# A change to a kernel

A Trainium2 kernel in raw Bass. Each change is traced through the code before it is run; then its result is given, and at the end why.

## The inputs

From the reference program:

~~~python
kernel_name = 'mk_macaron_d4_jaxref_r8_2a4abe'
~~~

The reference program's inputs, by name, type and shape:

~~~text
L0_attn_w: float32 [16, 256, 128]
L0_attn_Wq: float32 [128, 128]
L0_attn_Wk: float32 [128, 128]
L0_attn_Wv: float32 [128, 128]
L0_attn_Wr: float32 [128, 128]
L0_attn_u_bias: float32 [16, 8]
L0_attn_v_bias: float32 [16, 8]
L0_ffn_bn_gamma: float32 [128]
L0_ffn_bn_beta: float32 [128]
L0_ffn_w_q: float32 [2048, 128]
L0_ffn_keys_p: float32 [8, 32, 2, 128]
L0_ffn_down: float32 [8192, 128]
L0_ffn_up: float32 [8192, 128]
L1_attn_W_qkv: float32 [384, 128]
L1_attn_W_o: float32 [128, 128]
L1_ffn_wqkv: float32 [2, 128, 1536]
L1_ffn_q_scale: float32 [2, 64]
L1_ffn_k_scale: float32 [2, 64]
L1_ffn_wo: float32 [2, 512, 128]
L1_ffn_ln_g: float32 [2, 128]
L1_ffn_ln_b: float32 [2, 128]
L1_ffn_w1: float32 [2, 128, 682]
L1_ffn_b1: float32 [2, 682]
L1_ffn_w2: float32 [2, 341, 128]
L1_ffn_b2: float32 [2, 128]
L2_attn_W_q: float32 [128, 128]
L2_attn_W_k: float32 [128, 128]
L2_attn_W_v: float32 [128, 128]
L2_attn_b_q: float32 [128]
L2_attn_b_k: float32 [128]
L2_attn_b_v: float32 [128]
L2_ffn_router_w: float32 [128, 64]
L2_ffn_gate_w: float32 [64, 128, 64]
L2_ffn_up_w: float32 [64, 128, 64]
L2_ffn_down_w: float32 [64, 64, 128]
L2_ffn_shared_gate_w: float32 [128, 64]
L2_ffn_shared_up_w: float32 [128, 64]
L2_ffn_shared_down_w: float32 [64, 128]
L3_attn_latent_queries: float32 [1, 64, 16, 8]
L3_attn_W_k: float32 [128, 128]
L3_attn_W_v: float32 [128, 128]
L3_attn_W_g: float32 [1024, 128]
L3_attn_W_p: float32 [128, 128]
L3_ffn_w_gate: int32 [384, 128]
L3_ffn_w_up: int32 [384, 128]
L3_ffn_w_down: int32 [128, 384]
~~~

## The kernel

This version passes the check below. Parts that the changes do not touch are left out, as marked.

~~~python
from contextlib import ExitStack
import numpy as np
import concourse.bass as bass
from concourse import mybir
F32 = mybir.dt.float32
I32 = mybir.dt.int32
U32 = mybir.dt.uint32
ALU = mybir.AluOpType
ACT = mybir.ActivationFunctionType
AX = mybir.AxisListType.X
ds = bass.ds
P = 128
D = 128
NB = 16
L = 256
T = NB * L
AHEAD = 2 * L
NT = T // P
BLK = 512
NBLK = T // BLK
# ... lines 21 to 26 left out
    def sb(self, name, shape, dt=F32):
        return self.ctx.enter_context(self.nc.sbuf_tensor(f"{self.tag}_{name}", shape, dt))
# ... lines 29 to 40 left out
def constants():
# ... lines 42 to 76 left out
    for c in range(64):
        m = c % 32
        sign = -1 if c < 32 else 1
        sc = base[m] ** power
        t[:, 0, 0, c], t[:, 0, 1, c] = np.cos(j * inv[m]) * sc * 8.0, np.cos(j * inv[m]) / sc
# ... lines 82 to 89 stand in the diff
    out["latent_mask"] = np.concatenate([m, m], 0).astype(f)
    own = np.zeros((P, 2, 32), f)
    for k in range(2):
# ... lines 93 to 104 stand in the diff
    return out
def load(eng, dst, src, sem):
    return eng.dma_start(dst, src, allow_slow_non_contiguous=True).then_inc(sem, 16)
QUARTER = NT // 4
def enter_stream(nc, x, X, ident):
    with Phase(nc, "enter") as ph:
        raw = ph.sb("raw", [P, NT, D])
        turned = ph.ps("turned", [P, NBLK, BLK])
        loaded = [ph.sem(f"loaded{q}") for q in range(4)]
        turned_up = ph.sem("turned_up")
        rows = x.rearrange("b (u p) c -> p (b u) c", p=P)
# ... lines 116 to 138 left out
def leave_stream(nc, X, out, ident):
    with Phase(nc, "leave") as ph:
        rows = ph.sb("rows", [P, NT, D])
        turned = ph.ps("turned", [P, NBLK, BLK])
# ... lines 143 to 171 left out
def layer_norm(nc, tag, X, XN, ones_mean, eps, learned=None):
    with Phase(nc, tag) as ph:
# ... lines 174 to 176 left out
        at = [slice(s * BLK, (s + 1) * BLK) for s in range(NBLK)]
# ... lines 178 to 180 left out
            loaded, zeroed, upper, lower, scaled = (ph.sem(n) for n in ("loaded", "zeroed", "upper", "lower", "scaled"))
        src = hs if learned else X
# ... lines 183 to 250 left out
def full_attention(nc, tag, R, XN, A, W, ident):
    scale = D ** -0.5
    with Phase(nc, tag) as ph:
        qT, kT = ph.sb("qT", [P, 2, L]), ph.sb("kT", [P, 2, L])
        V = ph.sb("V", [P, 3, 2, D])
        E = ph.sb("E", [P, 2, 2, L])
# ... lines 257 to 259 left out
        bias, bq = ph.sb("bias", [P, 3]), ph.sb("bq", [P, 1])
        PJ, VP = ph.ps("PJ", [P, 2, 512]), ph.ps("VP", [P, 512])
# ... lines 262 to 265 left out
        sm = {n: ph.sem(n) for n in names}
        with nc.Block() as block:
# ... lines 268 to 274 left out
            def _(pe):
# ... lines 276 to 295 left out
                def turn(b):
                    pe.wait_ge(sm["shared"], 2 * b + 2)
                    if b >= 2:
                        pe.wait_ge(sm["turned_copied"], b - 1)
                    for t in range(2):
                        for c in range(2):
                            o = pe.transpose(TU[:, b % 2, c, t, :], E[:, b % 2, t, c * P:(c + 1) * P], ident[:, :])
                    o.then_inc(sm["turned"], 1)
# ... lines 304 to 322 left out
            def _(act):
# ... lines 324 to 341 left out
                def copy(b):
                    act.wait_ge(sm["turned"], b + 1)
                    if b >= 2:
                        act.wait_ge(sm["valued"], b - 1)
                    act.activation(ET[:, b % 2, :, :, :], TU[:, b % 2, :, :, :], ACT.Copy).then_inc(sm["turned_copied"], 1)
# ... lines 347 to 394 left out
def strip_attention(nc, tag, kind, R, XN, A, W, ident, shifted=None):
    rel = kind == "rel"
    NH, HD, G, WIN = 16, 8, 8, 384
    NW = 3 if rel else 2
    BF = mybir.dt.bfloat16
    scale = HD ** -0.5
    BEGIN, TAIL, PAIRS = G - 1, G - 1, NB * G
    NT = 1 if rel else 2
    blocks = [(0, 0), (1, 0), (0, 1), (1, 1)] if rel else [(0, 0), (1, 0), (1, 1)]
    keys = (lambda t: L) if rel else (lambda t: P * (t + 1))
    with Phase(nc, tag) as ph:
# ... lines 406 to 408 left out
        whole, rest1, rest2 = (ph.sb(n, [P, NW, L]) for n in ("whole", "rest1", "rest2"))
        part = ph.sb("part", [P, 2, 3, NW, L], BF)
# ... lines 411 to 421 left out
        if rel:
            ub, vb = ph.sb("ub", [P, 1]), ph.sb("vb", [P, 1])
            wr, emb = ph.sb("wr", [P, P]), ph.sb("emb", [P, 2 * L])
# ... lines 425 to 438 left out
        sm = {n: ph.sem(n) for n in names}
# ... lines 440 to 447 left out
        def inside(b, n):
            return not isinstance(b, int) or 0 <= n < NB
        def steps(eng, step):
# ... lines 451 to 476 left out
                    sp.sem_inc(sm["passed"], 1)
# ... lines 478 to 514 left out
                        pool.sem_inc(sm["passed"], 1)
# ... lines 516 to 520 left out
                            pool.sem_inc(sm["passed"], 1)
# ... lines 522 to 526 left out
                def split(n, par):
                    if not rel:
                        pool.wait_ge(sm["parts_made"], 2 * n + 2)
                        pool.tensor_tensor(whole[:, :, :], cross[:, 0, :, :], cross[:, 1, :, :], ALU.add).then_inc(sm["prepped"], 1)
                    pool.wait_ge(sm["prepped"], n + 1)
                    if not isinstance(n, int) or n > 1:
                        pool.wait_ge(sm["spread_qk"], G * (n - 1))
                        if rel:
                            pool.wait_ge(sm["spread_v"], G * (n - 1))
                    pool.sem_inc(sm["passed"], 1)
                    in_parts(sm["split"], whole[:, :, :], (rest1[:, :, :], rest2[:, :, :]),
                             [part[:, par, k, :, :] for k in range(3)], 5 * n)
# ... lines 539 to 582 left out
                def turn(b, j, h):
                    if not exists(b, j):
                        return
                    p = 16 * b + j
                    until(pe, sm["exped"], 4 * p + 2 * h + 2)
                    until(pe, sm["et_copied"], 2 * p + h + 1 - NT)
                    for i, (t, c) in enumerate(blocks):
                        o = pe.transpose(TU[:, h % NT, i, :], E[:, j % 2, h, t, c * P:(c + 1) * P], ident[:, :])
                    o.then_inc(sm["turned"], 1)
# ... lines 592 to 788 left out
                        dve.sem_inc(sm["passed"], 1)
# ... lines 790 to 861 left out
    NH, HD, G = 16, 8, 8
    BF = mybir.dt.bfloat16
# ... lines 864 to 873 left out
        whole, rest1, rest2 = (ph.sb(n, [P, 2, L]) for n in ("whole", "rest1", "rest2"))
        part = ph.sb("part", [P, 2, 3, 2, L], BF)
# ... lines 876 to 886 left out
        sm = {n: ph.sem(n) for n in names}
# ... lines 888 to 894 left out
        def inside(b, n):
            return not isinstance(b, int) or 0 <= n < NB
# ... lines 897 to 913 left out
                    sp.sem_inc(sm["passed"], 1)
# ... lines 915 to 922 left out
                    sp.sem_inc(sm["passed"], 1)
# ... lines 924 to 946 left out
                    pool.sem_inc(sm["passed"], 1)
# ... lines 948 to 954 left out
                    pool.sem_inc(sm["passed"], 1)
# ... lines 956 to 958 left out
                            pool.sem_inc(sm["passed"], 1)
                        pool.tensor_copy(part[:, par, k, :, :], rest[:, :, :]).then_inc(sm["split"], 1)
# ... lines 961 to 994 left out
                def turn(b, j, h):
                    if not exists(b, j):
                        return
                    p = 16 * b + j
                    until(pe, sm["exped"], 4 * p + 2 * h + 2)
                    until(pe, sm[f"et_copied{h}"], p)
                    for i, (t, c) in enumerate(blocks):
                        o = pe.transpose(TU[:, h, i, :], E[:, j % 2, h, t, c * P:(c + 1) * P], ident[:, :])
                    o.then_inc(sm["turned"], 1)
# ... lines 1004 to 1111 left out
                        dve.sem_inc(sm["passed"], 1)
# ... lines 1113 to 1155 left out
    BF = mybir.dt.bfloat16
# ... lines 1157 to 1164 left out
        mask, none = ph.sb("mask", [P, 4, P], BF), ph.sb("none", [P, 4, 64], BF)
        back = ph.sb("back", [P, 1])
# ... lines 1167 to 1180 left out
        sm = {n: ph.sem(n) for n in names}
# ... lines 1182 to 1227 left out
                pool.tensor_tensor(twice[:, 0:64], ident[:, 0:64], ident[:, 64:P], ALU.add).then_inc(sm["tables"], 1)
                pool.tensor_tensor(twice[:, 64:P], ident[:, 0:64], ident[:, 64:P], ALU.add).then_inc(sm["tables"], 1)
# ... lines 1230 to 1233 left out
                    pool.tensor_copy(mask[:, g, :], band[:, :]).then_inc(sm["tables"], 1)
                for t in range(2):
                    pool.tensor_tensor(tab[:, t, :, :, :], tab[:, t, :, :, :], qs[:, :, :, :], ALU.mult).then_inc(sm["tables"], 1)
# ... lines 1237 to 1253 left out
                    pool.tensor_tensor(E[u][:, :, :], E[u][:, :, :], share, ALU.mult).then_inc(sm["weighed"], 1)
# ... lines 1255 to 1312 left out
                def turn(bank, at, blocks):
                    if not (isinstance(at, int) and at == 0):
                        pe.wait_ge(sm[f"copied{bank}"], at)
                    for i, block_ in enumerate(blocks):
                        last = pe.transpose(TU[:, bank, i * P:(i + 1) * P], block_, ident[:, :])
                    last.then_inc(sm[f"turned{bank}"], 1)
# ... lines 1319 to 1409 left out
                def copy(bank, at, dst):
                    act.wait_ge(sm[f"turned{bank}"], at + 1)
                    act.activation(dst, TU[:, bank, :].rearrange("p (i c) -> p i c", i=4), ACT.Copy).then_inc(sm[f"copied{bank}"], 1)
# ... lines 1413 to 1489 left out
                def copy(at, dst):
                    dve.wait_ge(sm["turned1"], at + 1)
                    dve.tensor_copy(dst, TU[:, 1, :].rearrange("p (i c) -> p i c", i=4)).then_inc(sm["copied1"], 1)
# ... lines 1493 to 1541 left out
def gated_ffn(nc, tag, kind, R, XN, W, into=None):
    gelu = kind == "gelu"
    HID = 341 if gelu else 384
    NC = 3
    width = [min(P, HID - c * P) for c in range(NC)]
    U = 2
    with Phase(nc, tag) as ph:
        wg, wu = ph.sb("wg", [P, HID]), ph.sb("wu", [P, HID])
        wd = ph.sb("wd", [P, NC, D])
        gate_on, hid = ph.sb("gate_on", [P, 2, BLK]), ph.sb("hid", [P, U, NC, BLK])
        G, UP = ph.ps("G", [P, 2, BLK]), ph.ps("UP", [P, 2, BLK])
        OUT = ph.ps("OUT", [P, U, BLK])
        names = "loaded weights_ready gate_made up_made gated hidden out_made added".split()
        sm = {n: ph.sem(n) for n in names}
# ... lines 1556 to 1582 left out
                def down(s):
                    pe.wait_ge(sm["hidden"], NC * s + NC)
                    if s >= U:
                        pe.wait_ge(sm["added"], s - U + 1)
                    for c in range(NC):
                        last = pe.matmul(OUT[:, s % U, :], wd[0:width[c], c, :], hid[0:width[c], s % U, c, :],
                                         start=c == 0, stop=c == NC - 1)
                    last.then_inc(sm["out_made"], 1)
# ... lines 1591 to 1648 left out
def latent_attention(nc, tag, X, XN, A, W, ident):
    scale = 8 ** -0.5
    NP_ = 8
    with Phase(nc, tag) as ph:
        wk, wkx, wv, wp = (ph.sb(n, [P, P]) for n in ("wk", "wkx", "wv", "wp"))
        wg = ph.sb("wg", [P, 1024])
# ... lines 1655 to 1657 left out
        own = ph.sb("own", [P, 2, 32])
        parts, kr = ph.sb("parts", [P, 2, P]), ph.sb("kr", [P, P])
# ... lines 1660 to 1674 left out
        sm = {n: ph.sem(n) for n in names}
# ... lines 1676 to 1681 left out
        with nc.Block() as block:
# ... lines 1683 to 1713 left out
            def _(pe):
# ... lines 1715 to 1770 left out
                def weigh(b):
# ... lines 1772 to 1781 left out
                    for k in range(2):
                        for c in range(4):
                            i = 2 * c + k
                            o = pe.matmul(ND[32 * c:32 * c + 32, L:2 * L], own[:, k, :], gT[:, i, :], start=k == 0, stop=k == 1,
                                          skip_group_check=True)
# ... lines 1787 to 1884 left out
                        dve.tensor_reduce(gmax[:, t, 8 * q:8 * q + 8], flat(GA[:, q, :]), AX, ALU.max).then_inc(sm["gmaxed"], 1)
# ... lines 1886 to 1942 left out
def product_key_experts(nc, tag, X, XN, A, W, ident, eps, beside=None):
    NH, NK, E = 8, 32, 1024
    U = 2
    RING, SG_RING, W_RING = 8, 2, 4
    with Phase(nc, tag) as ph:
# ... lines 1948 to 1950 left out
        down, up = ph.sb("down", [P, E]), ph.sb("up", [P, 8, P])
# ... lines 1952 to 1966 left out
        OUT, SIM = HT[:, 0, 0:P], HT[:, 1, :]
# ... lines 1968 to 1970 left out
        sm = {n: ph.sem(n) for n in names}
        loads = 16 * 6
        with nc.Block() as block:
# ... lines 1974 to 1983 left out
            def tiles(engine, body):
# ... lines 1985 to 1998 left out
            def _(pe):
# ... lines 2000 to 2007 left out
                def hidden(t):
                    for n in range(8):
                        if n == 4:
                            pe.wait_ge(sm["sim_copied"], t + 1)
                        o = pe.matmul(HT[:, n // 4, n % 4 * P:(n % 4 + 1) * P], down[:, n * P:(n + 1) * P], XN[:, ds(t * P, P)],
                                      start=True, stop=True)
                        if n % 4 == 3:
                            o.then_inc(sm["h_made"], 1)
# ... lines 2016 to 2075 left out
                dve.sem_inc(sm["weighed"], RING)
# ... lines 2077 to 2094 left out
                    dve.sem_inc(sm["passed"], 1)
                    for h in range(NH):
                        dve.max(top[:, h, :], sim[:, slot, 0, h, :])
                    dve.wait_ge(sm["weighed"], NH * tile + RING)
                    dve.sem_inc(sm["passed"], 1)
# ... lines 2100 to 2108 left out
                    dve.sem_inc(sm["passed"], 1)
# ... lines 2110 to 2132 left out
NE, CAP = 64, 64
NPAIR = NE // 2
SUMS = 4
SUM_ROWS = T + P
CLEARS = 16
CLEAR = SUMS * SUM_ROWS * D // P // CLEARS
def routed_experts(nc, tag, X, XN, A, W, ident, rows_dram, sums_dram, sums_cleared):
# ... lines 2140 to 2178 stand in the diff
                sp.wait_ge(sm["none_set"], 1)
                sp.dma_start(rows_dram[T:T + 1, :], none[:, :]).then_inc(sm["none_out"], 16)
                for q in range(2 * G):
                    sp.wait_ge(sm["rows_copied"], q + 1)
                    sp.dma_start(rows_dram[4 * q * P:(4 * q + 4) * P, 0:D].rearrange("(n p) c -> p n c", p=P),
                                 rows[:, 4 * q:4 * q + 4, :]).then_inc(sm["rows_out"], 16)
                for g in range(G):
                    sp.wait_ge(sm["walls"], g + 1)
                    sp.dma_start(rows_dram[K * g * P:(K * g + K) * P, D:D + NE].rearrange("(n p) c -> p n c", p=P),
                                 wts[:, g, :, :]).then_inc(sm["wts_out"], 16)
                sp.wait_ge(sm["none_out"], 16)
                sp.wait_ge(sm["rows_out"], 16 * 2 * G)
                sp.wait_ge(sm["wts_out"], 16 * G)
# ... lines 2192 to 2213 stand in the diff
                        o = pe.matmul(LR[:, g, s * NE:(s + 1) * NE], XN[:, n * P:(n + 1) * P], wr[:, :], start=True, stop=True)
                    o.then_inc(sm["logits"], 1)
                    for q in (2 * g, 2 * g + 1):
                        if q >= 4:
                            pe.wait_ge(sm["rows_copied"], q - 3)
                        for i in range(4):
# ... lines 2220 to 2250 stand in the diff
                    act.wait_ge(sm["logits"], g + 1)
                    act.activation(sc[:, g, :, :], LR[:, g, :].rearrange("p (k e) -> p k e", k=K), ACT.Sigmoid).then_inc(sm["scored"], 1)
                    for q in (2 * g, 2 * g + 1):
                        act.wait_ge(sm["rows_made"], q + 1)
# ... lines 2255 to 2257 left out
            def _(dve):
# ... lines 2259 to 2264 left out
                    dve.sem_inc(sm["passed"], 1)
# ... lines 2266 to 2275 left out
                    dve.tensor_tensor(by_group(masked[:, g, :, :]), by_group(sc[:, g, :, :]), opened, ALU.mult).then_inc(sm["masks"], 1)
                def best(g):
                    dve.wait_ge(sm["masks"], g + 1)
                    dve.sem_inc(sm["passed"], 1)
# ... lines 2280 to 2282 left out
                def leave(g):
                    dve.wait_ge(sm["topped"], g + 1)
                    dve.sem_inc(sm["passed"], 1)
                    for s in range(K):
                        o = dve.match_replace(left[:, g, s, :], top[:, g, s, :], masked[:, g, s, :], -1.0)
# ... lines 2288 to 2294 stand in the diff
                def clip(g):
                    dve.wait_ge(sm["tsums"], g + 1)
                    dve.tensor_scalar(tclip[:, g, :], tsum[:, g, :], 1e-9, None, ALU.max).then_inc(sm["tclips"], 1)
                def invert(g):
                    dve.wait_ge(sm["tclips"], g + 1)
                    dve.reciprocal(tinv[:, g, :], tclip[:, g, :]).then_inc(sm["tinvs"], 1)
# ... lines 2301 to 2311 stand in the diff
                        largest_of_groups(g)
                    for g in both:
                        order_groups(g)
# ... lines 2315 to 2320 left out
                    for g in both:
                        leave(g)
                        add_up(g)
# ... lines 2324 to 2347 stand in the diff
        xg = ph.sb("xg", [P, NPAIR, D + NE])
        wc = ph.sb("wc", [P, NPAIR])
        xT, gt, hm = (ph.sb(n, [P, 2, U, P]) for n in ("xT", "gt", "hm"))
# ... lines 2351 to 2358 stand in the diff
        with nc.Block() as block:
            @block.sync
            def _(sp):
                load(sp, lane[:, :], A["slot_lane"], sm["consts"])
# ... lines 2363 to 2368 stand in the diff
                    pool.sem_inc(sm["passed"], 1)
                    pool.indirect_dma_start(out=xg[:, n, :], out_offset=None, in_=rows_dram[:, :],
                                            in_offset=bass.IndirectOffsetOnAxis(ap=come[:, n:n + 1], axis=0)
# ... lines 2372 to 2376 left out
                    pool.sem_inc(sm["passed"], 1)
# ... lines 2378 to 2383 left out
                for n in range(NPAIR):
                    scatter(n)
                    if n + PQ < NPAIR:
                        gather(n + PQ)
                for p in range(2):
# ... lines 2389 to 2414 stand in the diff
                    for s in range(U):
                        pe.wait_ge(gathered[U * g + s], 16)
                        o = pe.transpose(XT[:, s * P:(s + 1) * P], xg[:, U * g + s, 0:D], ident[:, :])
# ... lines 2418 to 2423 stand in the diff
                        for s in range(U):
                            o = pe.matmul(ps[:, s * P:(s + 1) * P], w[:, U * g + s, :, :].rearrange("p e i -> p (e i)"),
                                          xT[:, g % 2, s, :], start=True, stop=True)
                        o.then_inc(sm[made], 1)
                def down(g):
                    pe.wait_ge(sm["hids"], g + 1)
                    if g >= 2:
                        pe.wait_ge(sm["results"], g - 1)
# ... lines 2432 to 2470 stand in the diff
                        act.wait_ge(sm["ups_made"], g - 1)
                    act.activation(xT[:, g % 2, :, :], XT[:, :].rearrange("p (s c) -> p s c", s=U), ACT.Copy).then_inc(sm["copied"], 1)
                def gate(g):
                    act.wait_ge(sm["gates_made"], g + 1)
# ... lines 2475 to 2519 stand in the diff
                    dve.wait_ge(sm["gated"], g + 1)
                    dve.wait_ge(sm["ups_made"], g + 1)
                    if g >= 2:
                        dve.wait_ge(sm["outs"], g - 1)
                    for e in range(2):
                        half = slice(64 * e, 64 * e + 64)
                        o = dve.tensor_tensor(hm[half, g % 2, :, half], UP[half, :].rearrange("p (s c) -> p s c", s=U)[:, :, half],
                                              gt[half, g % 2, :, half], ALU.mult)
                    o.then_inc(sm["hids"], 1)
                def result(g):
                    for s in range(U):
                        dve.wait_ge(gathered[U * g + s], 16)
                    for e in range(2):
                        half = slice(64 * e, 64 * e + 64)
                        first, step = U * g * (D + NE) + D + 2 * U * g + e, D + NE + 2
                        own = xg[half, :, :].rearrange("p n c -> p (n c)")[:, first:first + (U - 1) * step + 1:step]
# ... lines 2536 to 2541 left out
                            dve.wait_ge(added[p], 16 * 2 * (g - 2))
                    each = wc[:, U * g:U * g + U].rearrange("p (s o) -> p s o", o=1).broadcast_to([P, U, P])
# ... lines 2544 to 2571 stand in the diff
        back = ph.sb("back", [P, R, SUMS, 4, P])
        sgw, suw, sdw = ph.sb("sgw", [P, 64]), ph.sb("suw", [P, 64]), ph.sb("sdw", [64, P])
        gt, hid = ph.sb("gt", [64, 2, BLK]), ph.sb("hid", [64, 2, BLK])
        SG, SU, OUT = ph.ps("SG", [P, 2, 512]), ph.ps("SU", [P, 2, 512]), ph.ps("OUT", [P, 2, 512])
        names = "loaded g_made u_made gated hids out_made used added".split()
        sm = {n: ph.sem(n) for n in names}
        back_in = [ph.sem(f"back_in{r}") for r in range(R)]
        with nc.Block() as block:
# ... lines 2580 to 2621 left out
            def _(dve):
                def hidden(g):
                    dve.wait_ge(sm["gated"], g + 1)
                    dve.wait_ge(sm["u_made"], g + 1)
                    if g >= 2:
                        dve.wait_ge(sm["out_made"], g - 1)
                    dve.tensor_tensor(hid[:, g % 2, :], SU[0:64, g % 2, :], gt[:, g % 2, :], ALU.mult).then_inc(sm["hids"], 1)
# ... lines 2629 to 2635 left out
def build(nc, a, out):
    C = {n[2:]: v for n, v in a.items() if n.startswith("c_")}
    rows_dram = nc.dram_tensor("token_rows", (T + 1, D + NE), F32).ap()
    sums_dram = [nc.dram_tensor(f"expert_sums{n}", (SUMS * SUM_ROWS, D), F32).ap() for n in range(2)]
    sums_cleared = [nc.alloc_semaphore(f"sums_cleared{n}") for n in range(2)]
    shifted_dram = nc.dram_tensor("shifted_rows", (8, 2, P, 768), F32).ap()
    strips_dram = nc.dram_tensor("strip_rows", (2, 8, 16, 8, 2, L), mybir.dt.bfloat16).ap()
    with ExitStack() as ctx:
        def sb(name, shape):
            return ctx.enter_context(nc.sbuf_tensor(name, shape, F32))
        X, XN = sb("X", [P, T]), sb("XN", [P, T + AHEAD])
        nothing = sb("nothing", [P, CLEAR])
        ident, ones_mean, eps = sb("ident", [P, P]), sb("ones_mean", [P, P]), sb("eps", [P, 1])
        with Phase(nc, "common") as ph:
            loaded = ph.sem("loaded")
# ... lines 2651 to 2768 left out
~~~

## The check

Each version is built for the chip and then run in the instruction-level simulator with its race detector on. The run must end, and the outputs must be finite and agree with the reference within bounds. A version can fail by a data race, a semaphore race, a deadlock, NaN or inf, wrong values, a read of memory that it has not written, or a refusal by the build. The simulator fills memory that was never written with NaN and refuses most reads of bytes that still belong to an earlier tile.

## Change 1, to the kernel above

~~~diff
--- before.py
+++ after.py
@@ -82,8 +82,6 @@
         t[:, 1, 0, c], t[:, 1, 1, c] = sign * np.sin(j * inv[m]) * sc * 8.0, sign * np.sin(j * inv[m]) / sc
     out["xpos_rows"] = t.reshape(2, P, 2, 2, 64).transpose(1, 0, 2, 3, 4).astype(f)
     out["block64"] = np.kron(np.eye(2), np.ones((64, 64))).astype(f)
-    out["tri"] = (np.arange(P)[:, None] < np.arange(P)[None, :]).astype(f)
-    out["ones"] = np.ones((P, P), f)
     out["token"] = (np.arange(P, dtype=f)[:, None] + P * np.arange(NT, dtype=f)[None, :]).astype(f)
     lat = np.arange(64)
     m = np.where(lat[None, :] <= lat[:, None], 0.0, -1e30)
@@ -93,12 +91,14 @@
         for s in range(2):
             own[64 * s:64 * s + 64, k, (2 * k + s) * 8:(2 * k + s) * 8 + 8] = 1
     out["own_channels"] = own
-    part = np.zeros((P, NT, 32), f)
-    part[:, :, 0], part[:, :, 1], part[:, :, 2] = np.arange(NT), np.arange(P)[:, None], 1
-    out["token_parts"] = part
-    whole = np.zeros((4, 32, 2), f)
-    whole[:, 0], whole[:, 1], whole[:, 2] = P, 1, -T
-    out["token_whole"] = whole.reshape(P, 2)
+    lanes, tiles = np.arange(P), np.arange(P) % NT
+    finder = np.zeros((P, 2 * P + CAP + 2), f)
+    finder[:, 0:P] = lanes[:, None] <= lanes[None, :]
+    finder[:, P:2 * P] = (lanes[:, None] // NT == lanes[None, :] // NT) & (tiles[:, None] < tiles[None, :])
+    finder[:, 2 * P] = P * (tiles - NT)
+    finder[:, 2 * P + 1] = lanes % CAP + 1
+    finder[:, 2 * P + 2:] = np.arange(CAP)[None, :] + 1
+    out["finder"] = finder
     out["slot_lane"] = np.arange(P, dtype=f)[:, None]
     half = np.arange(P)[:, None] // 64
     out["slot_base"] = (T + (2 * (np.arange(NPAIR)[None, :] % 2) + half) * SUM_ROWS).astype(f)
@@ -2140,39 +2140,38 @@
     BF = mybir.dt.bfloat16
     with Phase(nc, tag) as keep:
         keep.sems.append(sums_cleared)
-        place = keep.sb("place", [P, NT, NE], BF)
-        part, whole = keep.sb("part", [P, NT, 32], BF), keep.sb("whole", [P, 2])
+        sel = keep.sb("sel", [P, NE, NT], BF)
+        finder, steps = keep.sb("finder", [P, 2 * P + CAP + 2]), keep.sb("steps", [P, 2 * P], BF)
+        hot = keep.sb("hot", [P, NE // 4, 4, CAP], BF)
         wg, wu = keep.sb("wg", [P, NPAIR, 2, 64]), keep.sb("wu", [P, NPAIR, 2, 64])
         wd = keep.sb("wd", [P, NPAIR, P])
         weights_in = keep.sem("weights_in")
-        route(nc, tag + "r", XN, A, W, ident, rows_dram, place, part, whole, wg, wu, wd, weights_in)
-        run_experts(nc, tag + "e", A, ident, rows_dram, sums_dram, sums_cleared, place, part, whole, wg, wu, wd, weights_in)
+        route(nc, tag + "r", XN, A, W, ident, rows_dram, sel, finder, steps, hot, wg, wu, wd, weights_in)
+        run_experts(nc, tag + "e", A, ident, rows_dram, sums_dram, sums_cleared, sel, finder, steps, hot, wg, wu, wd, weights_in)
         combine(nc, tag + "c", X, XN, W, ident, sums_dram)
-def route(nc, tag, XN, A, W, ident, rows_dram, place, part, whole, wg, wu, wd, weights_in):
+def route(nc, tag, XN, A, W, ident, rows_dram, sel, finder, steps, hot, wg, wu, wd, weights_in):
     BF = mybir.dt.bfloat16
     G, K = 4, 8
     with Phase(nc, tag) as ph:
         wr = ph.sb("wr", [P, NE])
-        trif, onesf = ph.sb("trif", [P, P]), ph.sb("onesf", [P, P])
-        tri, ones = ph.sb("tri", [P, P], BF), ph.sb("ones", [P, P], BF)
-        parts, none = ph.sb("parts", [P, NT, 32]), ph.sb("none", [1, D + NE])
+        none = ph.sb("none", [1, D + NE])
         rows = ph.sb("rows", [P, NT, D])
         sc, masked, left, wsel, wts = (ph.sb(n, [P, G, K, NE]) for n in ("sc", "masked", "left", "wsel", "wts"))
-        sel = ph.sb("sel", [P, G, K, NE], BF)
         gmax, gtop, gopen, top = (ph.sb(n, [P, G, K, 8]) for n in ("gmax", "gtop", "gopen", "top"))
         tsum, tclip, tinv, share = (ph.sb(n, [P, G, K]) for n in ("tsum", "tclip", "tinv", "share"))
         LR, TR = ph.ps("LR", [P, G, 512]), ph.ps("TR", [P, 4, 512])
-        names = ("loaded parts_in tables part_set none_set none_out logits rows_made scored rows_copied rows_out gmaxed gtopped "
-                 "gopened masks topped lefted selected tsums tclips tinvs shares wsels walls wts_out counted passed").split()
+        names = ("loaded tables none_set none_out logits rows_made scored rows_copied rows_out gmaxed gtopped "
+                 "gopened masks topped lefted selected tsums tclips tinvs shares wsels walls wts_out passed").split()
         sm = {n: ph.sem(n) for n in names}
         def by_group(ap):
             return ap.rearrange("p k (g e) -> p (k g) e", e=8)
+        def chosen(g):
+            return sel[:, :, K * g:K * g + K].rearrange("p e k -> p k e")
         with nc.Block() as block:
             @block.sync
             def _(sp):
-                for dst, src in ((wr, W["router"]), (trif, A["tri"]), (onesf, A["ones"]), (whole, A["token_whole"])):
-                    load(sp, dst[:, :], src, sm["loaded"])
-                load(sp, parts[:, :, :], A["token_parts"], sm["parts_in"])
+                load(sp, wr[:, :], W["router"], sm["loaded"])
+                load(sp, finder[:, :], A["finder"], sm["loaded"])
                 load(sp, wg[:, :, :, :], W["gate"], weights_in)
                 load(sp, wu[:, :, :, :], W["up"], weights_in)
                 load(sp, wd[:, :, :], W["down"], weights_in)
@@ -2192,22 +2191,20 @@
             @block.gpsimd
             def _(pool):
                 pool.memset(none[:, :], 0.0).then_inc(sm["none_set"], 1)
-                pool.wait_ge(sm["loaded"], 64)
-                pool.tensor_copy(tri[:, :], trif[:, :]).then_inc(sm["tables"], 1)
-                pool.tensor_copy(ones[:, :], onesf[:, :]).then_inc(sm["tables"], 1)
-                pool.wait_ge(sm["parts_in"], 16)
-                pool.tensor_copy(part[:, :, :], parts[:, :, :]).then_inc(sm["part_set"], 1)
+                pool.memset(hot[:, :, :, :], 0.0).then_inc(sm["tables"], 1)
+                pool.wait_ge(sm["loaded"], 32)
+                pool.tensor_copy(steps[:, :], finder[:, 0:2 * P]).then_inc(sm["tables"], 1)
                 for g in range(G):
                     pool.wait_ge(sm["selected"], g + 1)
-                    pool.tensor_tensor(wsel[:, g, :, :], sel[:, g, :, :], masked[:, g, :, :], ALU.mult).then_inc(sm["wsels"], 1)
+                    pool.tensor_tensor(wsel[:, g, :, :], chosen(g), masked[:, g, :, :], ALU.mult).then_inc(sm["wsels"], 1)
                     pool.wait_ge(sm["shares"], g + 1)
                     pool.wait_ge(sm["wsels"], g + 1)
                     each = share[:, g, :].rearrange("p (k o) -> p k o", o=1).broadcast_to([P, K, NE])
                     pool.tensor_tensor(wts[:, g, :, :], wsel[:, g, :, :], each, ALU.mult).then_inc(sm["walls"], 1)
-                pool.wait_ge(sm["part_set"], 1)
+                pool.wait_ge(sm["tables"], 2)
             @block.tensor
             def _(pe):
-                pe.wait_ge(sm["loaded"], 64)
+                pe.wait_ge(sm["loaded"], 32)
                 for g in range(G):
                     for s in range(K):
                         n = K * g + s
@@ -2220,31 +2217,6 @@
                             n = 4 * q + i
                             o = pe.transpose(TR[:, q % 4, i * P:(i + 1) * P], XN[:, n * P:(n + 1) * P], ident[:, :])
                         o.then_inc(sm["rows_made"], 1)
-                pe.wait_ge(sm["tables"], 2)
-                def earlier(g, first, last):
-                    for m in range(first, last):
-                        whole_tile = sel[:, m // K, m % K, :].rearrange("p (o e) -> p o e", o=1).broadcast_to([P, K, NE])
-                        pe.matmul(LR[:, g, :], ones[:, :], whole_tile, start=m == 0, stop=False, skip_group_check=True)
-                def inside(g):
-                    pe.matmul(LR[:, g, :], tri[:, :], sel[:, g, :, :], start=g == 0, stop=False, skip_group_check=True)
-                    for s in range(K - 1):
-                        later = sel[:, g, s, :].rearrange("p (o e) -> p o e", o=1).broadcast_to([P, K - 1 - s, NE])
-                        o = pe.matmul(LR[:, g, (s + 1) * NE:], ones[:, :], later, start=False, stop=s == K - 2,
-                                      skip_group_check=True)
-                    o.then_inc(sm["counted"], 1)
-                pe.wait_ge(sm["scored"], G)
-                pe.wait_ge(sm["selected"], 1)
-                inside(0)
-                earlier(1, 0, K)
-                pe.wait_ge(sm["selected"], 2)
-                inside(1)
-                earlier(2, 0, 2 * K)
-                earlier(3, 0, 2 * K)
-                pe.wait_ge(sm["selected"], 3)
-                inside(2)
-                earlier(3, 2 * K, 3 * K)
-                pe.wait_ge(sm["selected"], 4)
-                inside(3)
             @block.scalar
             def _(act):
                 for g in range(G):
@@ -2288,7 +2260,7 @@
                     o.then_inc(sm["lefted"], 1)
                 def select(g):
                     dve.wait_ge(sm["lefted"], g + 1)
-                    dve.tensor_tensor(sel[:, g, :, :], left[:, g, :, :], masked[:, g, :, :], ALU.not_equal).then_inc(sm["selected"], 1)
+                    dve.tensor_tensor(chosen(g), left[:, g, :, :], masked[:, g, :, :], ALU.not_equal).then_inc(sm["selected"], 1)
                 def add_up(g):
                     dve.wait_ge(sm["topped"], g + 1)
                     dve.tensor_reduce(tsum[:, g, :], top[:, g, :, :], AX, ALU.add).then_inc(sm["tsums"], 1)
@@ -2301,11 +2273,6 @@
                 def scale(g):
                     dve.wait_ge(sm["tinvs"], g + 1)
                     dve.tensor_scalar(share[:, g, :], tinv[:, g, :], 2.5, None, ALU.mult).then_inc(sm["shares"], 1)
-                def put(g):
-                    dve.wait_ge(sm["counted"], g + 1)
-                    dve.wait_ge(sm["selected"], g + 1)
-                    dve.scalar_tensor_tensor(place[:, K * g:K * g + K, :].rearrange("p n e -> p (n e)"), LR[:, g, :], 1.0,
-                                             sel[:, g, :, :].rearrange("p k e -> p (k e)"), ALU.add, ALU.mult)
                 for pair in (0, 2):
                     both = (pair, pair + 1)
                     for g in both:
@@ -2324,24 +2291,18 @@
                     for g in both:
                         select(g)
                         clip(g)
-                    if pair == 2:
-                        put(0)
                     for g in both:
                         invert(g)
-                    if pair == 2:
-                        put(1)
                     for g in both:
                         scale(g)
-                put(2)
-                put(3)
-def run_experts(nc, tag, A, ident, rows_dram, sums_dram, sums_cleared, place, part, whole, wg, wu, wd, weights_in):
+def run_experts(nc, tag, A, ident, rows_dram, sums_dram, sums_cleared, sel, finder, steps, hot, wg, wu, wd, weights_in):
     BF = mybir.dt.bfloat16
     NQ, EQ, PQ = 4, NE // 4, NPAIR // 4
-    CG, NC = 4, CAP // 4
-    R, U, GR = 3, 4, NPAIR // 4
+    U, GR, NG = 4, NPAIR // 4, NE // 4
     with Phase(nc, tag) as ph:
-        hot = ph.sb("hot", [P, R, NC, NT, EQ], BF)
-        found = ph.sb("found", [P, 2, EQ, CAP])
+        upto, tally, before = ph.sb("upto", [P, NG, P], BF), ph.sb("tally", [P, NG], BF), ph.sb("before", [P, NG])
+        ahead, within = ph.sb("ahead", [P, 2, 4, CAP]), ph.sb("within", [P, 2, 4, CAP])
+        short, at_lane = ph.sb("short", [P, 2, 4, P - 1], BF), ph.sb("at_lane", [P, NPAIR])
         lane, base = ph.sb("lane", [P, 1]), ph.sb("base", [P, NPAIR])
         slot, spare, row = (ph.sb(n, [P, NPAIR]) for n in ("slot", "spare", "row"))
         come, go = ph.sb("come", [P, NPAIR], I32), ph.sb("go", [P, NPAIR], I32)
@@ -2351,8 +2312,10 @@
         res = ph.sb("res", [P, 3, U, P])
         IN, TOK, XT = ph.ps("IN", [P, 2, 512]), ph.ps("TOK", [P, 512]), ph.ps("XT", [P, 512])
         GT, UP, OUT = ph.ps("GT", [P, 512]), ph.ps("UP", [P, 512]), ph.ps("OUT", [P, 2, 512])
-        names = ("consts cleared hots used kept named slotted spared rowed come_set go_set turned copied gates_made ups_made gated "
-                 "hids outs weighed results passed").split()
+        COUNT = (OUT[:, 0, :], OUT[:, 1, :], GT[:, :], UP[:, :])
+        ahead_of = finder[:, 2 * P + 2:].rearrange("p (o c) -> p o c", o=1).broadcast_to([P, 4, CAP])
+        names = ("consts cleared counted tallied based before_set saved aheads withins hots looked shorts laned slotted spared rowed "
+                 "come_set go_set turned copied gates_made ups_made gated hids outs weighed results passed").split()
         sm = {n: ph.sem(n) for n in names}
         gathered = [ph.sem(f"gathered{n}") for n in range(NPAIR)]
         added = [ph.sem(f"added{n}") for n in range(2)]
@@ -2363,6 +2326,7 @@
                 load(sp, base[:, :], A["slot_base"], sm["consts"])
             @block.gpsimd
             def _(pool):
+                pool.tensor_copy(upto[:, :, P - 1], finder[:, 2 * P:2 * P + 1].broadcast_to([P, NG])).then_inc(sm["cleared"], 1)
                 pool.memset(hm[:, :, :, :], 0.0).then_inc(sm["cleared"], 1)
                 def gather(n):
                     pool.wait_ge(sm["come_set"], n // PQ + 1)
@@ -2389,26 +2353,24 @@
                     pool.wait_ge(added[p], 16 * (NPAIR // 2))
             @block.tensor
             def _(pe):
-                pe.wait_ge(weights_in, 48)
-                def look(q, c):
-                    k = CG * q + c
-                    pe.wait_ge(sm["hots"], k + 1)
-                    if k >= 2:
-                        pe.wait_ge(sm["kept"], k - 1)
-                    for n in range(NT):
-                        at = slice(32 * (n % 4), 32 * (n % 4) + 32)
-                        o = pe.matmul(IN[at, k % 2, 0:NC * EQ], part[:, n, :], hot[:, k % R, :, n, :], start=n < 4, stop=n >= NT - 4,
-                                      skip_group_check=True)
-                    o.then_inc(sm["used"], 1)
-                def name(q):
-                    pe.wait_ge(sm["kept"], CG * q + CG)
-                    if q >= 1:
-                        pe.wait_ge(sm["slotted"], q)
-                    for i in range(PQ):
-                        n = PQ * q + i
-                        o = pe.matmul(TOK[:, 2 * n:2 * n + 2], found[:, q % 2, 2 * i:2 * i + 2, :].rearrange("p e c -> p (e c)"),
-                                      whole[:, :], start=True, stop=True)
-                    o.then_inc(sm["named"], 1)
+                def count(q):
+                    for i in range(4):
+                        n = 4 * q + i
+                        o = pe.matmul(COUNT[q][:, i * P:(i + 1) * P], sel[:, 4 * n:4 * n + 4, :].rearrange("p e n -> p (e n)"),
+                                      steps[:, 0:P], start=True, stop=True)
+                    o.then_inc(sm["counted"], 1)
+                def look(q):
+                    pe.wait_ge(sm["hots"], q + 1)
+                    pe.wait_ge(sm["saved"], 4 * q + 4)
+                    pe.wait_ge(sm["cleared"], 2)
+                    for k in range(2):
+                        if q >= 1:
+                            pe.wait_ge(sm["slotted"], 2 * q - 1 + k)
+                        for i in range(4):
+                            n = PQ * q + 4 * k + i
+                            own = hot[:, n // 2, n % 2 * 2:n % 2 * 2 + 2, :].rearrange("p e c -> p (e c)")
+                            o = pe.matmul(IN[:, k, i * P:(i + 1) * P], own, upto[:, n // 2, :], start=True, stop=True)
+                        o.then_inc(sm["looked"], 1)
                 def turn(g):
                     if g >= 1:
                         pe.wait_ge(sm["copied"], g)
@@ -2418,6 +2380,8 @@
                     o.then_inc(sm["turned"], 1)
                 def gate_and_up(g):
                     pe.wait_ge(sm["copied"], g + 1)
+                    if g == 0:
+                        pe.wait_ge(sm["saved"], NG)
                     if g >= 1:
                         pe.wait_ge(sm["hids"], g)
                     for w, ps, made in ((wg, GT, "gates_made"), (wu, UP, "ups_made")):
@@ -2432,39 +2396,27 @@
                     for s in range(U):
                         o = pe.matmul(OUT[:, g % 2, s * P:(s + 1) * P], hm[:, g % 2, s, :], wd[:, U * g + s, :], start=True, stop=True)
                     o.then_inc(sm["outs"], 1)
-                for q in range(NQ + 2):
-                    a, b = 2 * q - 2, 2 * q - 3
-                    if q < NQ:
-                        look(q, 0)
-                    if 0 <= b < GR:
-                        turn(b)
-                    if q < NQ:
-                        look(q, 1)
-                    if 0 <= b < GR:
-                        gate_and_up(b)
-                    if q < NQ:
-                        look(q, 2)
-                    if 0 <= b < GR:
-                        down(b)
-                    if 0 <= a < GR:
-                        turn(a)
-                    if q < NQ:
-                        look(q, 3)
-                    if 0 <= a < GR:
-                        gate_and_up(a)
-                    if q < NQ:
-                        name(q)
-                    if 0 <= a < GR:
-                        down(a)
+                for q in range(NQ):
+                    count(q)
+                pe.wait_ge(sm["tallied"], NQ)
+                pe.matmul(TOK[:, 0:NG], steps[:, P:2 * P], tally[:, :], start=True, stop=True
+                          ).then_inc(sm["based"], 1)
+                pe.wait_ge(sm["before_set"], 1)
+                look(0)
+                look(1)
+                look(2)
+                pe.wait_ge(weights_in, 48)
+                for g in range(GR):
+                    turn(g)
+                    gate_and_up(g)
+                    if g == 0:
+                        look(3)
+                    down(g)
             @block.scalar
             def _(act):
-                def keep(q, c):
-                    k = CG * q + c
-                    act.wait_ge(sm["used"], k + 1)
-                    if q >= 2:
-                        act.wait_ge(sm["named"], q - 1)
-                    act.activation(found[:, q % 2, :, c * NC:(c + 1) * NC].rearrange("p e c -> p c e"),
-                                   IN[:, k % 2, 0:NC * EQ].rearrange("p (c e) -> p c e", c=NC), ACT.Copy).then_inc(sm["kept"], 1)
+                def save(n):
+                    act.activation(upto[:, n, 0:P - 1], COUNT[n // 4][:, n % 4 * P:n % 4 * P + P - 1], ACT.Identity,
+                                   bias=before[:, n:n + 1]).then_inc(sm["saved"], 1)
                 def copy(g):
                     act.wait_ge(sm["turned"], g + 1)
                     if g >= 2:
@@ -2475,45 +2427,57 @@
                     if g >= 2:
                         act.wait_ge(sm["hids"], g - 1)
                     act.activation(gt[:, g % 2, :, :], GT[:, :].rearrange("p (s c) -> p s c", s=U), ACT.Silu).then_inc(sm["gated"], 1)
-                for q in range(NQ + 2):
-                    a, b = 2 * q - 2, 2 * q - 3
-                    if q < NQ:
-                        keep(q, 0)
-                    if 0 <= b < GR:
-                        copy(b)
-                    if q < NQ:
-                        keep(q, 1)
-                    if 0 <= b < GR:
-                        gate(b)
-                    if q < NQ:
-                        keep(q, 2)
-                    if 0 <= a < GR:
-                        copy(a)
-                    if q < NQ:
-                        keep(q, 3)
-                    if 0 <= a < GR:
-                        gate(a)
+                act.wait_ge(sm["before_set"], 1)
+                for n in range(NG):
+                    save(n)
+                for g in range(GR):
+                    copy(g)
+                    gate(g)
             @block.vector
             def _(dve):
-                def mark(q, c, first, last):
-                    k = CG * q + c
-                    if first == 0 and k >= R:
-                        dve.wait_ge(sm["used"], k - R + 1)
-                    for i in range(first, last):
-                        o = dve.tensor_scalar(hot[:, k % R, i, :, :], place[:, :, EQ * q:EQ * q + EQ], float(NC * c + i + 1), None,
-                                              ALU.is_equal)
-                    if last == NC:
-                        o.then_inc(sm["hots"], 1)
+                def tell(q):
+                    dve.wait_ge(sm["counted"], q + 1)
+                    dve.tensor_copy(tally[:, 4 * q:4 * q + 4], COUNT[q].rearrange("p (n c) -> p n c", c=P)[:, :, P - 1]
+                                    ).then_inc(sm["tallied"], 1)
+                def mark(q):
+                    base_ = before[:, 4 * q:4 * q + 4].rearrange("p (n o) -> p n o", o=1).broadcast_to([P, 4, CAP])
+                    own = tally[:, 4 * q:4 * q + 4].rearrange("p (n o) -> p n o", o=1).broadcast_to([P, 4, CAP])
+                    if q >= 2:
+                        dve.wait_ge(sm["hots"], q - 1)
+                    dve.tensor_tensor(ahead[:, q % 2, :, :], ahead_of, base_, ALU.subtract).then_inc(sm["aheads"], 1)
+                    dve.wait_ge(sm["aheads"], q + 1)
+                    dve.tensor_tensor(within[:, q % 2, :, :], own, ahead[:, q % 2, :, :], ALU.is_ge).then_inc(sm["withins"], 1)
+                    dve.wait_ge(sm["withins"], q + 1)
+                    dve.sem_inc(sm["passed"], 1)
+                    for e in range(4):
+                        rows = slice(NT * e, NT * e + NT)
+                        o = dve.scalar_tensor_tensor(hot[rows, 4 * q:4 * q + 4, e, :], ahead[rows, q % 2, :, :], 0.0,
+                                                     within[rows, q % 2, :, :], ALU.is_gt, ALU.mult)
+                    o.then_inc(sm["hots"], 1)
+                def lanes(q):
+                    counts = IN[:, :, :].rearrange("p k (n c) -> p k n c", c=P)
+                    for k in range(2):
+                        dve.wait_ge(sm["looked"], 2 * q + k + 1)
+                        if q >= 1:
+                            dve.wait_ge(sm["laned"], 2 * q - 1 + k)
+                        dve.tensor_scalar(short[:, k, :, :], counts[:, k, :, 0:P - 1], finder[:, 2 * P + 1:2 * P + 2],
+                                          None, ALU.is_lt).then_inc(sm["shorts"], 1)
+                    for k in range(2):
+                        at = PQ * q + 4 * k
+                        dve.wait_ge(sm["shorts"], 2 * q + k + 1)
+                        dve.tensor_reduce(at_lane[:, at:at + 4], short[:, k, :, :], AX, ALU.add).then_inc(sm["laned"], 1)
+                    for k in range(2):
+                        at = PQ * q + 4 * k
+                        dve.wait_ge(sm["laned"], 2 * q + k + 1)
+                        dve.tensor_tensor(slot[:, at:at + 4], counts[:, k, :, P - 1], at_lane[:, at:at + 4], ALU.add
+                                          ).then_inc(sm["slotted"], 1)
                 def set_rows(q):
                     at = slice(PQ * q, PQ * q + PQ)
-                    dve.wait_ge(sm["named"], q + 1)
-                    dve.tensor_copy(slot[:, at], TOK[:, 2 * PQ * q:2 * PQ * (q + 1)].rearrange("p (n k) -> p n k", k=2)[:, :, 0]
-                                    ).then_inc(sm["slotted"], 1)
-                    dve.wait_ge(sm["slotted"], q + 1)
-                    dve.tensor_scalar(come[:, at], slot[:, at], float(T), None, ALU.add).then_inc(sm["come_set"], 1)
+                    dve.wait_ge(sm["slotted"], 2 * q + 2)
+                    dve.tensor_scalar(come[:, at], slot[:, at], 0.0, float(T), ALU.min, ALU.add).then_inc(sm["come_set"], 1)
                     dve.tensor_scalar(spare[:, at], slot[:, at], 0.0, lane[:, 0:1], ALU.is_ge, ALU.mult).then_inc(sm["spared"], 1)
                     dve.wait_ge(sm["spared"], q + 1)
-                    dve.tensor_tensor(row[:, at], slot[:, at], spare[:, at], ALU.add).then_inc(sm["rowed"], 1)
+                    dve.scalar_tensor_tensor(row[:, at], slot[:, at], 0.0, spare[:, at], ALU.min, ALU.add).then_inc(sm["rowed"], 1)
                     dve.wait_ge(sm["rowed"], q + 1)
                     dve.tensor_tensor(go[:, at], row[:, at], base[:, at], ALU.add).then_inc(sm["go_set"], 1)
                 def hidden(g):
@@ -2544,28 +2508,29 @@
                     dve.tensor_tensor(res[:, g % 3, :, :], OUT[:, g % 2, :].rearrange("p (s c) -> p s c", s=U), each,
                                       ALU.mult).then_inc(sm["results"], 1)
                 dve.wait_ge(sm["consts"], 32)
-                dve.wait_ge(sm["cleared"], 1)
-                for q in range(NQ + 2):
-                    a, b = 2 * q - 2, 2 * q - 3
-                    if q < NQ:
-                        mark(q, 0, 0, NC // 2)
-                    if 1 <= q <= NQ:
-                        set_rows(q - 1)
-                    if 0 <= a - 2 < GR:
-                        result(a - 2)
-                    if q < NQ:
-                        mark(q, 0, NC // 2, NC)
-                        mark(q, 1, 0, NC)
-                    if 0 <= b < GR:
-                        hidden(b)
-                    if q < NQ:
-                        mark(q, 2, 0, NC)
-                    if 0 <= b < GR:
-                        result(b)
-                    if q < NQ:
-                        mark(q, 3, 0, NC)
-                    if 0 <= a < GR:
-                        hidden(a)
+                dve.wait_ge(sm["cleared"], 2)
+                for q in range(NQ):
+                    tell(q)
+                dve.wait_ge(sm["based"], 1)
+                dve.tensor_copy(before[:, :], TOK[:, 0:NG]).then_inc(sm["before_set"], 1)
+                dve.wait_ge(sm["before_set"], 1)
+                mark(0)
+                mark(1)
+                lanes(0)
+                set_rows(0)
+                mark(2)
+                lanes(1)
+                set_rows(1)
+                mark(3)
+                lanes(2)
+                set_rows(2)
+                hidden(0)
+                lanes(3)
+                set_rows(3)
+                result(0)
+                for g in range(1, GR):
+                    hidden(g)
+                    result(g)
 def combine(nc, tag, X, XN, W, ident, sums_dram):
     R = 3
     with Phase(nc, tag) as ph:
~~~

### Trace

1. The diff, in order.
   - Constants: `tri`, `ones`, `token_parts` and `token_whole` go. `finder` [128, 322] arrives.
   - Kept buffers: `place`, `part`, `whole` go. `sel` [P,64,32], `finder`, `steps`, `hot` [P,16,4,64] arrive.
   - Route: loads, Pool setup, `loaded` 64 to 32, strided `chosen(g)`; the PE prefix sums and DVE `put` go.
   - Experts, setup: new `upto`, `tally`, `before`, `ahead`, `within`, `short`, `at_lane`; `COUNT` lies over OUT's two banks, GT and UP; `cleared` reaches 2.
   - Experts, PE/ACT/DVE: `count`, `look`, `save`, `tell`, `mark`, `lanes`, changed `set_rows`, new issue orders.

2. Route counts. Two loads into `loaded` give 32, and Pool and PE wait for 32. `tables` gets 1 from the `hot` memset and 1 from the `steps` copy, and Pool's closing wait is 2. The removed `parts_in`, `part_set` and `counted` have no printed user left. Does anything unseen still name the removed constants? Those lines are left out.

3. `chosen(g)` is `sel[:, :, 8g:8g+8]` viewed as p k e, shape [P,8,64], steps 1 and 32. It matches `left` and `masked`. DVE select(1) may run while Pool reads `chosen(0)`. Do they share bytes? g=0 covers tiles 0..7 and g=1 tiles 8..15 of each 32-element row, so every 16-byte run is disjoint. Pool waits `selected` g+1 for its own group.

4. Crossing phases. `sel` is last written by DVE, `steps` and `hot` by Pool, `finder` by DMA. Pool ends with `tables` 2, and the DMA was awaited by PE and Pool. The `Phase` and block ends that separate route from experts are left out. The old `put(3)` wrote `place` with no increment and was read in the next phase, which shows what that boundary carries for an engine's last writes.

5. `count(q)`, n=4q+i: lhsT is 4 experts × 32 tiles = 128 columns, rhs `steps[:, 0:P]` with lane <= column. The result at partition (e,tile), column c is the inclusive count up to lane c; column 127 is the total, at most 128, exact in bf16. For q=3, n=15 reads experts 60..63, in bounds. Each bank holds four 128-column `start=True` results. By the Trainium skill's PSUM page a start clears bits, not data, so the earlier three survive since nothing accumulates.

6. `based`: lhsT `steps[:, P:2P]` is 1 where the 32-row group is equal and k's tile is lower. `before[p,n]` is therefore the total in earlier tiles, kept in fp32. PE waits `tallied` 4, DVE waits `based` 1, then `before_set` 1. DVE's later reads of `tally` are ordered through `based`, which PE raises only after `tallied` 4.

7. `mark(q)`: ahead = slot number − before; hot = (ahead > 0) × (tally >= ahead). Exactly one tile is marked per filled slot. The four operations write rows 0, 32, 64, 96, each with outputs and inputs in one quadrant. Bytes outside the own quarter were zeroed by Pool. Ring: mark(2) waits `hots` 1, mark(3) waits 2, matching mark(0) and mark(1). The last operation alone increments; the PSUM page states VectorE's queue is strict FIFO.

8. Does bf16 `upto` lose counts? `before` can be thousands, but those rows meet a zero in `hot`. In a marked tile before <= 63 and count <= 128, so at most 191, exact. Column 127 holds 128 × (tile − 32), between −4096 and −128, exact in bf16. ACT writes columns 0..126 and Pool column 127: disjoint, and PE waits for `saved` and `cleared` 2.

9. `look(q)`: pairs 8q..8q+7 use groups 4q..4q+3. `hots` q+1 and `saved` 4q+4 cover them; q=3 wants 16. Reuse of IN: look(1) waits `slotted` 1 for bank 0 and 2 for bank 1; look(3) waits 5 and 6. lanes(q-1) raises 2q-1 and 2q after its last read of each bank. No bank is written while DVE reads it.

10. `lanes(q)`: finder column 257 is c+1 on partition (e,c). Counting lanes 0..126 whose count is below c+1 gives the slot's lane, 127 included. slot = 128(tile−32)+lane, at most −1, so `come` is the token. An empty slot gives counts 0, lane 127, slot 127; `min` 0 gives come = T and go = base + lane, as the old zero slot did. The reduce writes fp32. `short` reuse waits `laned` 2q-1+k, which matches. The slot operation has only one PSUM input.

11. Bank conflict among COUNT users? `tell` reads finish before `tallied` 4, then `based`, then `before_set`, which ACT awaits before `save`. PE writes GT and UP only after `saved` 16, and OUT later in its own order. XT and IN are separate. The total is 2+1+1+1+1+2 = 8 banks.

12. Deadlock? PE goes look 0, 1, 2, turn(0), gate_and_up(0), look(3), down(0). DVE goes mark 0, 1, lanes(0), mark 2, lanes(1), mark 3, lanes(2), hidden(0), lanes(3), result(0). hidden(0) needs `gated` 1 and `ups_made` 1, raised before look(3). look(3) needs `hots` 4 and `slotted` 6, both before hidden(0). down(0) needs `hids` 1. turn(0) needs gathers 0..3, released by `come_set` 1.
    Later, turn(2) needs gathers 8..11, behind scatters of pairs 0..3, which need result(0); DVE reaches result(0) without turn(2). For g=7, hidden wants `outs` 6 and down wants `results` 6, both from earlier trips. ACT does all 16 saves first, needing only `before_set`. No cycle appears.

13. Weights: the 48 wait now precedes gate_and_up(0), the first user. ACT `Identity` takes a [P,1] fp32 bias, a form the ScalarE page allows. Pool touches no PSUM.

14. Space: kept buffers grow by 7936 bytes, route loses 9728, and experts loses 57344 bytes of `hot` and `found` against small additions. Experts' named semaphores rise from 21 to 28, plus 34 ring ones. `R`, `CG` and `NC` have no printed use left in `run_experts`.

15. No fault is found. The riskiest access is PE writing GT and UP over the saved counts; `pe.wait_ge(sm["saved"], NG)` closes it. The next is bf16 `upto`, closed by the bound 191. What remains is in unseen lines and in the interleaved `sel` accesses. The forecast is a pass.

Verdict before the run: it passes the check (chance of passing: 86 in 100).

### Result

The version passed the check.

## Why change 1 passed

A near version was refused by the build:

~~~text
AssertionError: matmul: the stationary operand (lhsT) lowers to [[2048, 128], [1, 4], [64, 32]], which must be a [K, M] pattern with exactly one free dimension (got 3 dims including the partition dim); slice or rearrange lhsT so its free dims merge (the compiler back end: "RHS AP can only have one free dimension")
  line 2150, in routed_experts: run_experts(nc, tag + "e", A, ident, rows_dram, sums_dram, sums_cleared, sel, finder, steps, hot, wg, wu, wd, weights_in)
  line 2351, in run_experts: @block.tensor
  line 2397, in _: count(q)
  line 2356, in count: o = pe.matmul(COUNT[q][:, i * P:(i + 1) * P], sel[:, :, 4 * n:4 * n + 4].rearrange("p n e -> p e n"),
~~~

From that version to this one (the hunks that bear on the fault; 10 others are left out):

~~~diff
--- before.py
+++ after.py
@@ -2141,6 +2141,6 @@
     with Phase(nc, tag) as keep:
         keep.sems.append(sums_cleared)
-        sel = keep.sb("sel", [P, NT, NE], BF)
-        finder, steps = keep.sb("finder", [P, 2 * P + CAP + 3]), keep.sb("steps", [P, 2 * P + 2], BF)
+        sel = keep.sb("sel", [P, NE, NT], BF)
+        finder, steps = keep.sb("finder", [P, 2 * P + CAP + 2]), keep.sb("steps", [P, 2 * P], BF)
         hot = keep.sb("hot", [P, NE // 4, 4, CAP], BF)
         wg, wu = keep.sb("wg", [P, NPAIR, 2, 64]), keep.sb("wu", [P, NPAIR, 2, 64])
@@ -2166,4 +2166,6 @@
         def by_group(ap):
             return ap.rearrange("p k (g e) -> p (k g) e", e=8)
+        def chosen(g):
+            return sel[:, :, K * g:K * g + K].rearrange("p e k -> p k e")
         with nc.Block() as block:
             @block.sync
@@ -2192,8 +2194,8 @@
                 pool.memset(hot[:, :, :, :], 0.0).then_inc(sm["tables"], 1)
                 pool.wait_ge(sm["loaded"], 32)
-                pool.tensor_copy(steps[:, :], finder[:, 0:2 * P + 2]).then_inc(sm["tables"], 1)
+                pool.tensor_copy(steps[:, :], finder[:, 0:2 * P]).then_inc(sm["tables"], 1)
                 for g in range(G):
                     pool.wait_ge(sm["selected"], g + 1)
-                    pool.tensor_tensor(wsel[:, g, :, :], sel[:, K * g:K * g + K, :], masked[:, g, :, :], ALU.mult).then_inc(sm["wsels"], 1)
+                    pool.tensor_tensor(wsel[:, g, :, :], chosen(g), masked[:, g, :, :], ALU.mult).then_inc(sm["wsels"], 1)
                     pool.wait_ge(sm["shares"], g + 1)
                     pool.wait_ge(sm["wsels"], g + 1)
@@ -2259,5 +2261,5 @@
                 def select(g):
                     dve.wait_ge(sm["lefted"], g + 1)
-                    dve.tensor_tensor(sel[:, K * g:K * g + K, :], left[:, g, :, :], masked[:, g, :, :], ALU.not_equal).then_inc(sm["selected"], 1)
+                    dve.tensor_tensor(chosen(g), left[:, g, :, :], masked[:, g, :, :], ALU.not_equal).then_inc(sm["selected"], 1)
                 def add_up(g):
                     dve.wait_ge(sm["topped"], g + 1)
@@ -2354,5 +2357,5 @@
                     for i in range(4):
                         n = 4 * q + i
-                        o = pe.matmul(COUNT[q][:, i * P:(i + 1) * P], sel[:, :, 4 * n:4 * n + 4].rearrange("p n e -> p e n"),
+                        o = pe.matmul(COUNT[q][:, i * P:(i + 1) * P], sel[:, 4 * n:4 * n + 4, :].rearrange("p e n -> p (e n)"),
                                       steps[:, 0:P], start=True, stop=True)
                     o.then_inc(sm["counted"], 1)
~~~

The easiest place to break was the weight operand of `count(q)`. The near version kept `sel` as `[P, NT, NE]` and passed `sel[:, :, 4 * n:4 * n + 4].rearrange("p n e -> p e n")`. The message prints its lowering: `[[2048, 128], [1, 4], [64, 32]]`. Four experts have step 1 and 32 tiles have step 64, so the two free dims cannot merge. The message gives the rule: lhsT must be a `[K, M]` pattern with exactly one free dimension.

Here `sel` is `[P, NE, NT]`. `sel[:, 4 * n:4 * n + 4, :].rearrange("p e n -> p (e n)")` has 4 experts at step 32 over 32 tiles at step 1, which is one run of 128 elements. The column order is still expert, then tile, as `lanes[:, None] // NT == lanes[None, :] // NT` and `rows = slice(NT * e, NT * e + NT)` require.

The stride moved to `chosen(g)`, used by DVE in `select` and by Pool for `wsel`. It has shape [P, 8, 64] with steps 1 and 32, matching `left` and `masked`. The passing run shows that those operands are accepted. Pool's `pool.wait_ge(sm["selected"], g + 1)` orders its read after the write.

On a chip. No chip run of this version is shown, and a pass in the simulator leaves that open.

The trace in hindsight. The forecast was right. Step 5 traced the deciding operand, found 4 experts × 32 tiles = 128 columns in the right order, but never tested whether they form one free dimension. That is the rule the near version broke, so the pass was reached without closing this risk.

One phrase in step 12 is false: "`gated` 1 and `ups_made` 1, raised before look(3)". ACT raises `gated` after `gates_made` 1, and nothing orders it before `look(3)`; the no-cycle conclusion stands.

Recounted and right: 7936, 9728 and 57344 bytes, 21 to 28 semaphores, 8 banks, bound 191. Steps 2 and 4 left removed constants and the phase boundary to unseen lines; the pass settles both for the simulator.

To carry over. When a change feeds a slice of a multi-dimensional buffer to a matmul as lhsT, write out its steps and counts and check that the free dims merge into one; if the layout is swapped to achieve this, check the column order and every other user's view.
